# A change to a kernel

A Trainium2 kernel in raw Bass. Each change is traced through the code before it is run; then its result is given, and at the end why.

## The inputs

The reference program's inputs, by name, type and shape:

~~~text
L0_attn_x: float32 [16, 256, 128]
L0_attn_Wq: float32 [128, 128]
L0_attn_bq: float32 [128]
L0_attn_Wk: float32 [128, 128]
L0_attn_bk: float32 [128]
L0_attn_Wv: float32 [128, 128]
L0_attn_bv: float32 [128]
L0_ffn_wqkv: float32 [2, 128, 1536]
L0_ffn_q_scale: float32 [2, 64]
L0_ffn_k_scale: float32 [2, 64]
L0_ffn_wo: float32 [2, 512, 128]
L0_ffn_ln_g: float32 [2, 128]
L0_ffn_ln_b: float32 [2, 128]
L0_ffn_w1: float32 [2, 128, 682]
L0_ffn_b1: float32 [2, 682]
L0_ffn_w2: float32 [2, 341, 128]
L0_ffn_b2: float32 [2, 128]
L1_attn_W_kqv: float32 [128, 384]
L1_attn_m: float32 [16, 1, 1]
L1_ffn_Wg: float32 [8, 128]
L1_ffn_bg: float32 [8]
L1_ffn_W1: float32 [8, 64, 128]
L1_ffn_W2: float32 [8, 128, 64]
~~~

## The kernel

This version passes the check below. Parts that the changes do not touch are left out, as marked.

~~~python
import math
from contextlib import ExitStack
import numpy as np
import concourse.bass as bass
from concourse import mybir
F32 = mybir.dt.float32
ALU = mybir.AluOpType
ACT = mybir.ActivationFunctionType
AX = mybir.AxisListType
P = 128
SEQ = 256
TPS = SEQ // P
LANES = 4
BANK = 512
LN_EPS = 1e-5
LOWEST = -3.0e38
MASKED = -1.0e30
HEADS_A, HD_A = 16, 8
QUADS = HEADS_A // 4
ITERS = 6
HEADS_B, HD_B, WIN = 8, 64, 64
INNER = HEADS_B * HD_B
HID = 341
EXPERTS, RANK = 8, 64
KEYS = 3 * P
MW = P + HD_A
SIGMA = 2.75 / 4.0
LOG_AND_EXP = "natural_log_exp_and_others"
class Signals:
    def __init__(self, nc, ctx, phase):
        self.sems, self.count, self.step = {}, {}, {}
        for lane in range(LANES):
            for engine in ("pe", "act", "dve", "pool"):
                self.sems[lane, engine] = ctx.enter_context(nc.semaphore(f"{phase}_{engine}_lane{lane}"))
                self.count[lane, engine] = 0
    def of(self, lane):
        def did(name):
            engine = name.split(".")[0]
            self.count[lane, engine] += 1
            self.step[lane, name] = (self.sems[lane, engine], self.count[lane, engine])
            return self.sems[lane, engine], 1
        def at(name):
            return self.step[lane, name]
        return did, at
class Loads:
    def __init__(self, nc, ctx, name):
        self.sem, self.count = ctx.enter_context(nc.semaphore(name)), 0
    def one(self):
        self.count += 16
        return self.sem, 16
    def all(self):
        return self.sem, self.count
def interleave(programs, stagger):
    left = [[programs[n], n * stagger] for n in range(len(programs))]
    while left:
        for entry in list(left):
            if entry[1] > 0:
                entry[1] -= 1
                continue
            ended = [next(p, "end") for p in entry[0]]
            if "end" in ended:
                assert all(e == "end" for e in ended), ended
                left.remove(entry)
def bc(ap, width):
    return ap.unsqueeze(len(ap.shape)).broadcast_to([*ap.shape, width])
def bass_four_blocks(nc, io):
    n_seq = io["x"].shape[0]
    n_tiles = n_seq * TPS
    pe, act, dve, pool, sp = nc.tensor, nc.scalar, nc.vector, nc.gpsimd, nc.sync
    top = ExitStack()
    with top:
        def sb(ctx, name, shape, dt=F32):
            return ctx.enter_context(nc.sbuf_tensor(name, shape, dt))
        psum = top.enter_context(nc.psum_tensor("psum", [P, 2 * LANES, BANK], F32))
# ... lines 75 to 81 left out
        TG = min(8, n_tiles)
        def both(lane):
            return psum[:, 2 * lane:2 * lane + 2, :]
        with ExitStack() as a:
            wq, wk, wv = sb(a, "a_wq", [P, P]), sb(a, "a_wk", [P, P]), sb(a, "a_wv", [P, P])
            bq, bk, bv = sb(a, "a_bq", [P, 1]), sb(a, "a_bk", [P, 1]), sb(a, "a_bv", [P, P])
            kern2 = sb(a, "kern2", [P, n_seq * HEADS_A, P])
            colmax = sb(a, "colmax", [P, n_seq * QUADS])
            peak_row = sb(a, "peak_row", [1, P])
            inv_c, scaled_inv_c = sb(a, "inv_c", [P, 1]), sb(a, "scaled_inv_c", [P, 1])
# ... lines 92 to 116 left out
            norm_dve = top.enter_context(nc.semaphore("norm_dve"))
            norm_act = top.enter_context(nc.semaphore("norm_act"))
            n_norm = [0]
            def norm_step():
                n_norm[0] += 1
                return norm_dve, 1
# ... lines 123 to 155 left out
            def pe_kern2(lane):
# ... lines 157 to 159 left out
                exps = (turn[lane][:, 0:4 * P].rearrange("p (j m) -> p j m", j=4), raw[lane][:, 4:8, :])
                for b in range(lane, n_seq, LANES):
                    if b >= LANES:
                        pe.wait_ge(*at("dve.colmax1"))
# ... lines 164 to 192 left out
            def act_kern2(lane):
                did, at = one.of(lane)
                b0 = psum[:, 2 * lane, :]
                exps = (turn[lane][:, 0:4 * P].rearrange("p (j m) -> p j m", j=4), raw[lane][:, 4:8, :])
                for b in range(lane, n_seq, LANES):
                    act.wait_ge(*at("pe.turned"))
                    act.activation(feat[lane], b0[:, 0:SEQ], ACT.Copy).then_inc(*did("act.copied"))
# ... lines 200 to 219 left out
            def dve_kern2(lane):
                did, at = one.of(lane)
                sm = small[lane]
                for b in range(lane, n_seq, LANES):
                    yield
                    dve.wait_ge(*at("act.copied"))
# ... lines 226 to 246 left out
            def pool_kern2(lane):
                did, at = one.of(lane)
                exps = (turn[lane][:, 0:4 * P].rearrange("p (j m) -> p j m", j=4), raw[lane][:, 4:8, :])
                for b in range(lane, n_seq, LANES):
                    yield
                    yield
# ... lines 253 to 256 left out
                    for g in range(0, QUADS, 2):
# ... lines 258 to 264 left out
                        yield
            interleave([(pe_kern2(n), dve_kern2(n), act_kern2(n), pool_kern2(n)) for n in range(min(LANES, n_seq))], 2)
            peak_dve, peak_pe = top.enter_context(nc.semaphore("peak_dve")), top.enter_context(nc.semaphore("peak_pe"))
            for mark in colmax_done:
# ... lines 269 to 285 left out
            def views(lane):
                st = state[lane]
                part = turn[lane][:, 0:4 * MW].rearrange("p (j c) -> p j c", j=4)
                lin = turn[lane][:, 4 * MW:8 * MW].rearrange("p (j c) -> p j c", j=4)
                diff = raw[lane][:, :, :].rearrange("p r m -> p (r m)")[:, 0:4 * MW].rearrange("p (j c) -> p j c", j=4)
                sep = turn[lane][:, 0:2 * P].rearrange("p (j m) -> p j m", j=2)
                turned = turn[lane][:, 0:8 * P].rearrange("p (r m) -> p r m", r=8)
                rows = raw[lane][:, 5:7, :].rearrange("p r m -> p (r m)")
                return st, part, lin, diff, sep, turned, rows
            def pe_nystrom(lane):
# ... lines 296 to 298 left out
                out_of = lambda j: two[:, j // 2, MW * (j % 2):MW * (j % 2) + MW]
                for b in range(lane, n_seq, LANES):
                    if b >= LANES:
                        pe.wait_ge(*at("dve.written"))
# ... lines 303 to 314 left out
                    for g in range(QUADS):
# ... lines 316 to 346 left out
                        for j in range(4):
                            mm = pe.matmul(b1[:, j * P:(j + 1) * P], raw[lane][:, j, :], raw[lane][:, j, :], start=True, stop=True)
                        mm.then_inc(*did("pe.squared"))
                        yield
                        for k in range(ITERS):
# ... lines 352 to 398 left out
            def act_nystrom(lane):
# ... lines 400 to 402 left out
                sm = small[lane]
                for b in range(lane, n_seq, LANES):
                    act.wait_ge(*at("pe.turned"))
                    act.activation(feat[lane], b0[:, 0:SEQ], ACT.Copy).then_inc(*did("act.copied"))
# ... lines 407 to 413 left out
                    for g in range(QUADS):
# ... lines 415 to 427 left out
                        yield
                        act.wait_ge(*at("pe.squared"))
                        act.activation(st[:, :, 0:P], quarters(b1), ACT.Copy, scale=scaled_inv_c[:, 0:1]).then_inc(*did("act.state"))
                        act.wait_ge(*at("act.state"))
# ... lines 432 to 459 left out
            def dve_nystrom(lane):
# ... lines 461 to 464 left out
                v_in = v_ext[lane][:, :, :, 0:HD_A]
                for b in range(lane, n_seq, LANES):
                    yield
                    dve.wait_ge(*at("pe.projected"))
# ... lines 469 to 543 left out
            def pool_nystrom(lane):
                did, at = two_.of(lane)
                st, part, lin, diff, sep, turned, rows = views(lane)
                def half_of(g, src):
                    two_heads = pick[:, 4 + 2 * (g // 2):6 + 2 * (g // 2)]
                    return src.unsqueeze(1).broadcast_to([P, 2, P]), bc(two_heads, P)
                for b in range(lane, n_seq, LANES):
                    yield
                    yield
# ... lines 553 to 555 left out
                    for g in range(QUADS):
# ... lines 557 to 567 left out
                        pool.tensor_tensor(sep, *half_of(g, k_lm[lane][:, :]), ALU.mult).then_inc(*did("pool.k_sep"))
                        for _ in range(5):
                            yield
                        if g < QUADS - 1:
                            pool.wait_ge(*at("pe.row"))
                            pool.tensor_tensor(sep, *half_of(g + 1, q_lm[lane][:, :]), ALU.mult).then_inc(*did("pool.sep"))
                        yield
            interleave([(pe_nystrom(n), dve_nystrom(n), act_nystrom(n), pool_nystrom(n)) for n in range(min(LANES, n_seq))], 6)
        nc.all_engine_barrier()
        wqkv = [sb(top, f"b_wqkv{n}", [P, 3 * INNER]) for n in range(2)]
        wo = [sb(top, f"b_wo{n}", [P, INNER // P, P]) for n in range(2)]
        rope = [sb(top, f"b_rope{n}", [P, 4, TPS, HD_B]) for n in range(2)]
        band = sb(top, "b_band", [P, KEYS])
        minus_half = sb(top, "minus_half", [P, 2 * HEADS_B])
        f_w1 = [sb(top, f"f_w1{n}", [P, 2 * HID]) for n in range(2)]
        f_w2 = [sb(top, f"f_w2{n}", [P, 3, P]) for n in range(2)]
        f_b1 = [sb(top, f"f_b1{n}", [P, 2, 3]) for n in range(2)]
        f_b2 = [sb(top, f"f_b2{n}", [P, P]) for n in range(2)]
        f_g = [sb(top, f"f_g{n}", [P, 1]) for n in range(2)]
        f_b = [sb(top, f"f_b{n}", [P, 1]) for n in range(2)]
        c_wq, c_wk = sb(top, "c_wq", [P, P]), sb(top, "c_wk", [P, P])
        c_wv = sb(top, "c_wv", [P, P])
        c_bias = sb(top, "c_bias", [P, HEADS_A, KEYS])
        d_wg, d_bg, d_order = (sb(top, f"d_{n}", [P, EXPERTS]) for n in ("wg", "bg", "order"))
        d_w1 = sb(top, "d_w1", [P, EXPERTS * RANK])
        d_w2 = sb(top, "d_w2", [P, EXPERTS * RANK // P, P])
        x_buf = [sb(top, f"x{n}", [P, TPS, P]) for n in range(LANES)]
        feats = [sb(top, f"feat{n}", [P, SEQ]) for n in range(LANES)]
        work = [sb(top, f"work{n}", [P, 3, TPS * INNER]) for n in range(LANES)]
        q_turn = [sb(top, f"q_turn{n}", [P, HEADS_B // 2, SEQ]) for n in range(LANES)]
        k_turn = [sb(top, f"k_turn{n}", [P, HEADS_B // 2, SEQ]) for n in range(LANES)]
        values = [sb(top, f"values{n}", [P, TPS, HEADS_B, HD_B + 1]) for n in range(LANES)]
        c_values = [sb(top, f"c_values{n}", [P, TPS, HEADS_A, HD_A + 1]) for n in range(LANES)]
        small = [sb(top, f"small{n}", [P, 160]) for n in range(LANES)]
        gain = [sb(top, f"b_gain{n}", [P, 4, HD_B]) for n in range(2)]
        slope, rel, causal = sb(top, "c_slope", [P, HEADS_A]), sb(top, "c_rel", [P, KEYS]), sb(top, "c_causal", [P, KEYS])
        x_in = [Loads(nc, top, f"load_x_lane{n}") for n in range(LANES)]
        x_out = [Loads(nc, top, f"store_lane{n}") for n in range(LANES)]
        b_load = [Loads(nc, top, f"load_b{n}") for n in range(2)]
        cd_load = Loads(nc, top, "load_cd")
        for n in range(min(LANES, n_seq)):
            sp.dma_start(x_buf[n][:, :, :], x_dram[:, TPS * n:TPS * n + TPS, :]).then_inc(*x_in[n].one())
        sp.dma_start(band[:, :], io["b_band"]).then_inc(*b_load[0].one())
        for n in range(2):
            sp.dma_start(rope[n][:, :, :, :], io["b_rope"]).then_inc(*b_load[n].one())
            for dst, src in ((wqkv[n][:, :], "b_wqkv"), (gain[n][:, :, :], "b_gain"), (wo[n][:, :, :], "b_wo"),
                             (f_w1[n][:, :], "f_w1"), (f_w2[n][:, :, :], "f_w2"), (f_b1[n][:, :, :], "f_b1"),
                             (f_b2[n][:, :], "f_b2"), (f_g[n][:, :], "f_g"), (f_b[n][:, :], "f_b")):
                sp.dma_start(dst, io[src][n]).then_inc(*b_load[n].one())
        for dst, src in ((slope[:, :], "c_slope"), (rel[:, :], "c_rel"), (causal[:, :], "c_causal"), (c_wq[:, :], "c_wq"),
                         (c_wk[:, :], "c_wk"), (c_wv[:, :], "c_wv"), (d_wg[:, :], "d_wg"), (d_bg[:, :], "d_bg"),
                         (d_order[:, :], "d_order"), (d_w1[:, :], "d_w1"), (d_w2[:, :, :], "d_w2")):
            sp.dma_start(dst, io[src]).then_inc(*cd_load.one())
        zeroed = top.enter_context(nc.semaphore("zeroed"))
        tables = top.enter_context(nc.semaphore("tables"))
        dve.memset(minus_half[:, :], -0.5)
        for n in range(LANES):
            dve.memset(feats[n][64:P, 0:1], 0.0)
            dve.memset(values[n][:, :, :, HD_B:HD_B + 1], 1.0)
            mark = pool.memset(c_values[n][:, :, :, HD_A:HD_A + 1], 1.0)
        mark.then_inc(zeroed, 1)
        dve.memset(small[0][:, 64:65], 0.0).then_inc(zeroed, 1)
        for engine in (pe, act, dve, pool):
            engine.wait_ge(zeroed, 2)
        act.preload_act_table_set(LOG_AND_EXP)
        seq = Signals(nc, top, "seq")
        head_of = lambda g, j: 8 * (g % 2) + 4 * (j // 2) + 2 * (g // 2) + j % 2
        norm_of = lambda sm: (sm[:, 64:76].rearrange("p (i s) -> p i s", i=TPS), sm[:, 76:80].rearrange("p (i s) -> p i s", i=TPS),
                              sm[:, 80:82], sm[:, 82:84])
        CHUNKS = [(0, P), (P, P), (2 * P, HID - 2 * P)]
        SPANS_B, SPANS_C = [(0, P), (P + P - WIN, KEYS)], [(0, P), (P, KEYS)]
        def dve_stats(lane, src):
            did, at = seq.of(lane)
            stats_, mv, var, rs = norm_of(small[lane])
            for i in range(TPS):
                mark = dve.bn_stats(stats_[:, i, :], src[:, i, :])
            mark.then_inc(*did("dve.stats"))
            dve.wait_ge(*at("dve.stats"))
            for i in range(TPS):
                mark = dve.bn_aggr(mv[:, i, :], stats_[:, i, :])
            mark.then_inc(*did("dve.aggr"))
            dve.wait_ge(*at("dve.aggr"))
            dve.tensor_scalar(var, mv[:, :, 1], LN_EPS, None, ALU.add).then_inc(*did("dve.var"))
        def pool_rstd(lane):
            did, at = seq.of(lane)
            stats_, mv, var, rs = norm_of(small[lane])
            pool.wait_ge(*at("dve.var"))
            pool.tensor_tensor(rs, var, minus_half[:, 0:TPS], ALU.pow).then_inc(*did("pool.rstd"))
        def dve_scale(lane, dst, src):
            did, at = seq.of(lane)
            stats_, mv, var, rs = norm_of(small[lane])
            dve.wait_ge(*at("pool.rstd"))
            for i in range(TPS):
                mark = dve.tensor_scalar(dst[:, i, :], src[:, i, :], mv[:, i, 0:1], rs[:, i:i + 1], ALU.subtract, ALU.mult)
            mark.then_inc(*did("dve.scaled"))
        def dve_residual(lane, x, here, again):
            did, at = seq.of(lane)
            dve_stats(lane, here)
            yield
            dve_scale(lane, here, here)
            dve.wait_ge(*at("dve.scaled"))
            dve.tensor_tensor(x, x, here, ALU.add).then_inc(*did("dve.x"))
            if again:
                dve.wait_ge(*at("dve.x"))
                dve_stats(lane, x)
                yield
                dve_scale(lane, here, x)
            yield
        def pool_residual(lane, again):
            pool_rstd(lane)
            yield
            if again:
                pool_rstd(lane)
                yield
            yield
        def idle(n):
            for _ in range(n):
                yield
        def pe_turn(lane, here):
            did, at = seq.of(lane)
            for i in range(TPS):
                mm = pe.transpose(psum[:, 2 * lane, i * P:(i + 1) * P], here[:, i, :], ident[:, :])
            mm.then_inc(*did("pe.turned"))
        def act_turn(lane, shift):
            did, at = seq.of(lane)
            dst, bank = feats[lane], psum[:, 2 * lane, :]
            act.wait_ge(*at("pe.turned"))
            if shift:
                act.activation(dst[0:64, :], bank[0:64, 0:SEQ], ACT.Copy)
                act.activation(dst[64:P, 1:SEQ], bank[64:P, 0:SEQ - 1], ACT.Copy).then_inc(*did("act.feat"))
            else:
                act.activation(dst[:, :], bank[:, 0:SEQ], ACT.Copy).then_inc(*did("act.feat"))
        def dve_peaks(lane, h, spans, bias, ex, sm):
            did, at = seq.of(lane)
            for i, (lo, hi) in enumerate(spans):
                mark = dve.tensor_tensor_reduce(out=ex[:, lo:hi], in0=psum[:, 2 * lane + h, lo:hi], in1=bias[:, lo:hi], scale=1.0,
                                                scalar=LOWEST, op0=ALU.add, op1=ALU.max, accum_out=sm[:, 2 * h + i:2 * h + i + 1])
            mark.then_inc(*did(f"dve.peak{h}"))
        def b_views(lane):
            x_, t1, t2 = (work[lane][:, n, :].rearrange("p (i c) -> p i c", i=TPS) for n in range(3))
            ex, et = (work[lane][:, n, 0:2 * KEYS].rearrange("p (h k) -> p h k", h=2) for n in range(2))
            o_rows = work[lane][:, 2, :].rearrange("p (i c) -> p i c", i=TPS)
            o_turn = work[lane][:, 0, :].rearrange("p (c t) -> p c t", c=4)
            return x_, t1, t2, ex, et, o_rows, o_turn
        def pe_local(lane, layer, here):
            did, at = seq.of(lane)
            hT = feats[lane]
            x_, t1, t2, ex, et, o_rows, o_turn = b_views(lane)
            b0 = psum[:, 2 * lane, :]
            pe_turn(lane, here)
            yield
            pe.wait_ge(*b_load[layer].all())
            pe.wait_ge(*at("act.feat"))
            for kind in range(2):
                if kind:
                    pe.wait_ge(*at("act.turned"))
                    pe.wait_ge(*at("dve.turned"))
                for i in range(TPS):
                    pe.matmul(psum[:, 2 * lane + i, :], hT[:, i * P:(i + 1) * P], wqkv[layer][:, kind * INNER:(kind + 1) * INNER],
                              start=True, stop=True).then_inc(*did(f"pe.projected{i}"))
                yield
                yield
                yield
                for i in range(TPS):
                    pe.wait_ge(*at(f"pool.roped{i}"))
                    for c in range(4):
                        mm = pe.transpose(psum[:, 2 * lane + i, c * P:(c + 1) * P], x_[:, i, c * P:(c + 1) * P], ident[:, :])
                    mm.then_inc(*did(f"pe.turned{i}"))
                yield
            pe.wait_ge(*at("act.turned"))
            pe.wait_ge(*at("dve.turned"))
            for i in range(TPS):
                pe.matmul(psum[:, 2 * lane + i, :], hT[:, i * P:(i + 1) * P], wqkv[layer][:, 2 * INNER:3 * INNER],
                          start=True, stop=True).then_inc(*did(f"pe.projected{i}"))
            yield
            pe.wait_ge(*at("act.v"))
            pe.wait_ge(*at("dve.v"))
            pe.wait_ge(*at("pool.gap"))
            for c in range(HEADS_B // 2):
                if c:
                    pe.wait_ge(*at("dve.o"))
                for i, (lo, hi) in enumerate(SPANS_B):
                    for h in range(2):
                        rows = slice(64 * h, 64 * h + 64)
                        mm = pe.matmul(psum[:, 2 * lane + h, lo:hi], q_turn[lane][rows, c, i * P:(i + 1) * P],
                                       k_turn[lane][rows, c, i * (P - WIN):i * (P - WIN) + hi - lo], start=True, stop=True)
                        if i:
                            mm.then_inc(*did(f"pe.scored{h}"))
                yield
                for h in range(2):
                    pe.wait_ge(*at(f"act.exped{h}"))
                    for n in range(3):
                        mm = pe.transpose(psum[:, 2 * lane + h, n * P:(n + 1) * P], ex[:, h, n * P:(n + 1) * P], ident[:, :])
                    mm.then_inc(*did(f"pe.turned{h}"))
                yield
                pe.wait_ge(*at("act.et0"))
                pe.wait_ge(*at("dve.et1"))
                for h in range(2):
                    for i in range(TPS):
                        out = b0[:, 65 * (2 * h + i):65 * (2 * h + i) + 65]
                        mm = pe.matmul(out, et[:, h, i * P:(i + 1) * P], values[lane][:, 0, 2 * c + h, :], start=True, stop=(i == 0))
                        if i:
                            mm = pe.matmul(out, et[:, h, 2 * P:KEYS], values[lane][:, 1, 2 * c + h, :], start=False, stop=True)
                mm.then_inc(*did("pe.o"))
                yield
            pe.wait_ge(*at("dve.o"))
            for i in range(TPS):
                for c in range(4):
                    mm = pe.transpose(psum[:, 2 * lane + i, c * P:(c + 1) * P], o_rows[:, i, c * P:(c + 1) * P], ident[:, :])
                mm.then_inc(*did(f"pe.turned{i}"))
            yield
            pe.wait_ge(*at("act.o_turn"))
            pe.wait_ge(*at("dve.o_turn"))
            for i in range(TPS):
                for c in range(4):
                    mm = pe.matmul(b0[:, i * P:(i + 1) * P], o_turn[:, c, i * P:(i + 1) * P], wo[layer][:, c, :],
                                   start=(c == 0), stop=(c == 3))
            mm.then_inc(*did("pe.wo"))
            yield
        def act_local(lane, layer):
            did, at = seq.of(lane)
            x_, t1, t2, ex, et, o_rows, o_turn = b_views(lane)
            sm = small[lane]
            quarters = lambda bank: bank.rearrange("p (c t) -> p c t", c=4)
            act_turn(lane, True)
            yield
            for kind in range(2):
                for i in range(TPS):
                    act.wait_ge(*at(f"pe.projected{i}"))
                    act.activation(x_[:, i, :], psum[:, 2 * lane + i, :], ACT.Copy).then_inc(*did(f"act.copied{i}"))
                    act.activation(t1[:, i, :], psum[:, 2 * lane + i, :], ACT.Square).then_inc(*did(f"act.squared{i}"))
                yield
                act.wait_ge(*at("dve.clipped"))
                act.activation(sm[:, 128:144], sm[:, 16:32], ACT.Ln).then_inc(*did("act.log"))
                act.wait_ge(*at("act.log"))
                norms = (sm[:, 96:112], sm[:, 32:48])[kind]
                act.activation(norms, sm[:, 128:144], ACT.Exp, scale=-0.5).then_inc(*did("act.norm"))
                yield
                yield
                act.wait_ge(*at("pe.turned0"))
                act.activation((q_turn, k_turn)[kind][lane][:, :, 0:P], quarters(psum[:, 2 * lane, :]), ACT.Copy).then_inc(*did("act.turned"))
                yield
            act.wait_ge(*at("pe.projected0"))
            act.activation(values[lane][:, 0, :, 0:HD_B], psum[:, 2 * lane, :].rearrange("p (h d) -> p h d", d=HD_B),
                           ACT.Copy).then_inc(*did("act.v"))
            yield
            for c in range(HEADS_B // 2):
                for h in range(2):
                    eights = sm[:, 48:64].rearrange("p (i h) -> p h i", i=TPS)[:, 2 * c + h, :]
                    act.wait_ge(*at("dve.negated"))
                    for i, (lo, hi) in enumerate(SPANS_B):
                        mark = act.activation(ex[:, h, lo:hi], ex[:, h, lo:hi], ACT.Exp, bias=sm[:, 4 + 2 * h + i:5 + 2 * h + i],
                                              scale=eights[:, i:i + 1])
                    mark.then_inc(*did(f"act.exped{h}"))
                yield
                act.wait_ge(*at("pe.turned0"))
                act.activation(et[:, 0, :], psum[:, 2 * lane, 0:KEYS], ACT.Copy).then_inc(*did("act.et0"))
                yield
                yield
            act.wait_ge(*at("pe.turned0"))
            act.activation(o_turn[:, :, 0:P], quarters(psum[:, 2 * lane, :]), ACT.Copy).then_inc(*did("act.o_turn"))
            yield
            yield
        def dve_local(lane, layer, here):
            did, at = seq.of(lane)
            x_, t1, t2, ex, et, o_rows, o_turn = b_views(lane)
            sm, b0, b1 = small[lane], psum[:, 2 * lane, :], psum[:, 2 * lane + 1, :]
            quarters = lambda bank: bank.rearrange("p (c t) -> p c t", c=4)
            yield
            for kind in range(2):
                yield
                for i in range(TPS):
                    dve.wait_ge(*at(f"act.squared{i}"))
                    mark = dve.tensor_reduce(out=sm[:, 16 + HEADS_B * i:16 + HEADS_B * (i + 1)], axis=AX.X, op=ALU.add,
                                             in_=t1[:, i, :].rearrange("p (h d) -> p h d", d=HD_B))
                mark.then_inc(*did("dve.ss"))
                dve.wait_ge(*at("dve.ss"))
                dve.tensor_scalar(sm[:, 16:32], sm[:, 16:32], 1e-24, None, ALU.max).then_inc(*did("dve.clipped"))
                yield
                if kind == 0:
                    dve.wait_ge(*at("act.norm"))
                    dve.tensor_scalar(sm[:, 112:128], sm[:, 96:112], -8.0, None, ALU.mult)
                    dve.tensor_scalar(sm[:, 48:64], sm[:, 96:112], 8.0, None, ALU.mult).then_inc(*did("dve.q_scaled"))
                yield
                dve.wait_ge(*at("pe.turned1"))
                dve.tensor_copy((q_turn, k_turn)[kind][lane][:, :, P:SEQ], quarters(b1)).then_inc(*did("dve.turned"))
                yield
            dve.wait_ge(*at("pe.projected1"))
            dve.tensor_copy(values[lane][:, 1, :, 0:HD_B], b1.rearrange("p (h d) -> p h d", d=HD_B)).then_inc(*did("dve.v"))
            dve.wait_ge(*at("dve.q_scaled"))
            yield
            for c in range(HEADS_B // 2):
                for h in range(2):
                    dve.wait_ge(*at(f"pe.scored{h}"))
                    dve_peaks(lane, h, SPANS_B, band, ex[:, h, :], sm)
                minus = sm[:, 112:128].rearrange("p (i h) -> p h i", i=TPS)[:, 2 * c:2 * c + 2, :]
                pair = lambda lo: sm[:, lo:lo + 4].rearrange("p (h i) -> p h i", h=2)
                dve.wait_ge(*at("dve.peak1"))
                dve.tensor_tensor(pair(4), pair(0), minus, ALU.mult).then_inc(*did("dve.negated"))
                yield
                dve.wait_ge(*at("pe.turned1"))
                dve.tensor_copy(et[:, 1, :], b1[:, 0:KEYS]).then_inc(*did("dve.et1"))
                yield
                dve.wait_ge(*at("pe.o"))
                o = b0[:, 0:260].rearrange("p (h i e) -> p h i e", h=2, i=2)
                dve.reciprocal(pair(8), o[:, :, :, HD_B]).then_inc(*did("dve.inv"))
                dve.wait_ge(*at("dve.inv"))
                dve.tensor_tensor(o_rows[:, :, c * P:(c + 1) * P].rearrange("p i (h d) -> p h i d", h=2), o[:, :, :, 0:HD_B],
                                  bc(pair(8), HD_B), ALU.mult).then_inc(*did("dve.o"))
                yield
            dve.wait_ge(*at("pe.turned1"))
            dve.tensor_copy(o_turn[:, :, P:SEQ], quarters(b1)).then_inc(*did("dve.o_turn"))
            yield
            dve.wait_ge(*at("pe.wo"))
            dve.tensor_tensor(here, here, b0[:, 0:SEQ].rearrange("p (i d) -> p i d", i=TPS), ALU.add).then_inc(*did("dve.here"))
            yield
        def pool_local(lane, layer):
            did, at = seq.of(lane)
            x_, t1, t2, ex, et, o_rows, o_turn = b_views(lane)
            sm = small[lane]
            by_head = lambda t, i: t[:, i, :].rearrange("p (h d) -> p h d", d=HD_B)
            hh = HD_B // 2
            yield
            pool.wait_ge(tables, layer + 1)
            for kind in range(2):
                for i in range(TPS):
                    sin = rope[layer][:, 2 * kind + 1, i, :].unsqueeze(1).broadcast_to([P, HEADS_B, HD_B])
                    pool.wait_ge(*at(f"act.copied{i}"))
                    pool.tensor_tensor(by_head(t2, i)[:, :, 0:hh], by_head(x_, i)[:, :, hh:], sin[:, :, 0:hh], ALU.mult)
                    pool.tensor_tensor(by_head(t2, i)[:, :, hh:], by_head(x_, i)[:, :, 0:hh], sin[:, :, hh:],
                                       ALU.mult).then_inc(*did(f"pool.sined{i}"))
# ... lines 899 to 1007 left out
        def pool_forward(lane, layer, here):
            did, at = seq.of(lane)
            yield
            pool.wait_ge(*at("pe.shifted"))
            pool.tensor_tensor(here, here, f_b2[layer][:, :].unsqueeze(1).broadcast_to([P, TPS, P]), ALU.add).then_inc(*did("pool.biased"))
            yield
            pool_rstd(lane)
            yield
            for _ in range(5):
                yield
        def c_views(lane):
            q_t, k_t, rows = (work[lane][:, i, 2 * KEYS:2 * KEYS + SEQ] for i in range(3))
            ex = work[lane][:, 0, 0:2 * KEYS].rearrange("p (h k) -> p h k", h=2)
            exp_t = work[lane][:, 1:3, 0:2 * KEYS].rearrange("p n (h k) -> p n h k", h=2)
            return q_t, k_t, rows, ex, exp_t
# ... lines 1023 to 1140 left out
        def pool_causal(lane):
            did, at = seq.of(lane)
            q_t, k_t, rows, ex, exp_t = c_views(lane)
            yield
            pool.wait_ge(*at("act.k"))
            pool.tensor_tensor(k_turn[lane][:, :, :], k_t.unsqueeze(1).broadcast_to([P, 4, SEQ]), bc(pick[:, 0:4], SEQ),
                               ALU.mult).then_inc(*did("pool.apart"))
            yield
            yield
            for _ in range(6 * QUADS):
                yield
        def d_views(lane):
            hid, hid_t = (work[lane][:, n, :].rearrange("p (i c) -> p i c", i=TPS) for n in range(2))
            by_tile = [work[lane][:, 2, 16 * n:16 * n + 16].rearrange("p (i e) -> p i e", i=TPS) for n in range(5)]
            by_row = [work[lane][:, 2, 128 + TPS * n:128 + TPS * (n + 1)] for n in range(5)]
            return hid, hid_t, by_tile, by_row
# ... lines 1157 to 1166 left out
            mm.then_inc(*did("pe.logits"))
            yield
            pe.wait_ge(*at("dve.logits"))
            for i in range(TPS):
                mm = pe.matmul(two[:, i, :], hT[:, i * P:(i + 1) * P], d_w1[:, :], start=True, stop=True)
            mm.then_inc(*did("pe.hid"))
            yield
            yield
            pe.wait_ge(*at("dve.weighted"))
            for i in range(TPS):
                for c in range(4):
                    mm = pe.transpose(two[:, i, c * P:(c + 1) * P], hid[:, i, c * P:(c + 1) * P], ident[:, :])
            mm.then_inc(*did("pe.hid_t"))
            yield
            pe.wait_ge(*at("act.half"))
            pe.wait_ge(*at("dve.half"))
            for i in range(TPS):
                for c in range(4):
                    mm = pe.matmul(b0[:, i * P:(i + 1) * P], hid_t[:, i, c * P:(c + 1) * P], d_w2[:, c, :],
                                   start=(c == 0), stop=(c == 3))
            mm.then_inc(*did("pe.out"))
            yield
        def act_experts(lane):
            did, at = seq.of(lane)
            hid, hid_t, by_tile, (v1, v2, m_, gap, e_) = d_views(lane)
            act_turn(lane, False)
            yield
            yield
            act.wait_ge(*at("dve.gap"))
            act.activation(e_, gap, ACT.Exp).then_inc(*did("act.e"))
            act.wait_ge(*at("pe.hid"))
            act.activation(hid, both(lane), ACT.Gelu).then_inc(*did("act.hid"))
            act.preload_act_table_set(LOG_AND_EXP)
            yield
            yield
            act.wait_ge(*at("pe.hid_t"))
            act.activation(hid_t[:, 0, :], psum[:, 2 * lane, :], ACT.Copy).then_inc(*did("act.half"))
            yield
            yield
        def dve_experts(lane, here):
            did, at = seq.of(lane)
            b0 = psum[:, 2 * lane, :]
            hid, hid_t, (logits, gates, hot1, hot2, rest), (v1, v2, m_, gap, e_) = d_views(lane)
            all_tiles = lambda t: t[:, :].unsqueeze(1).broadcast_to([P, TPS, EXPERTS])
            def one_hot(dst, values, v):
                dve.tensor_tensor(dst, values, bc(v, EXPERTS), ALU.is_equal).then_inc(*did("dve.equal"))
                dve.wait_ge(*at("dve.equal"))
                dve.tensor_tensor(dst, dst, all_tiles(d_order), ALU.mult).then_inc(*did("dve.ranked"))
                dve.wait_ge(*at("dve.ranked"))
                dve.tensor_reduce(out=m_, in_=dst, axis=AX.X, op=ALU.max).then_inc(*did("dve.first"))
                dve.wait_ge(*at("dve.first"))
                dve.tensor_tensor(dst, dst, bc(m_, EXPERTS), ALU.is_equal).then_inc(*did("dve.hot"))
                dve.wait_ge(*at("dve.hot"))
            yield
            dve.wait_ge(*at("pe.logits"))
            dve.tensor_tensor(logits, b0[:, 0:TPS * EXPERTS].rearrange("p (i e) -> p i e", i=TPS), all_tiles(d_bg),
                              ALU.add).then_inc(*did("dve.logits"))
            yield
            dve.wait_ge(*at("dve.logits"))
            dve.tensor_reduce(out=v1, in_=logits, axis=AX.X, op=ALU.max).then_inc(*did("dve.v1"))
            dve.wait_ge(*at("dve.v1"))
            one_hot(hot1, logits, v1)
            dve.scalar_tensor_tensor(out=rest, in0=hot1, scalar=LOWEST, in1=logits, op0=ALU.mult, op1=ALU.add).then_inc(*did("dve.rest"))
            dve.wait_ge(*at("dve.rest"))
            dve.tensor_reduce(out=v2, in_=rest, axis=AX.X, op=ALU.max).then_inc(*did("dve.v2"))
            dve.wait_ge(*at("dve.v2"))
            one_hot(hot2, rest, v2)
            dve.tensor_tensor(gap, v2, v1, ALU.subtract).then_inc(*did("dve.gap"))
            yield
            dve.wait_ge(*at("act.e"))
            dve.tensor_scalar(m_, e_, 1.0, None, ALU.add).then_inc(*did("dve.e1"))
            dve.wait_ge(*at("dve.e1"))
            dve.reciprocal(v1, m_).then_inc(*did("dve.g1"))
            dve.wait_ge(*at("dve.g1"))
            dve.tensor_tensor(v2, e_, v1, ALU.mult).then_inc(*did("dve.g2"))
            dve.tensor_tensor(hot1, hot1, bc(v1, EXPERTS), ALU.mult)
            dve.wait_ge(*at("dve.g2"))
            dve.tensor_tensor(hot2, hot2, bc(v2, EXPERTS), ALU.mult).then_inc(*did("dve.hots"))
            dve.wait_ge(*at("dve.hots"))
            dve.tensor_tensor(gates, hot1, hot2, ALU.add).then_inc(*did("dve.gates"))
            dve.wait_ge(*at("dve.gates"))
            dve.wait_ge(*at("act.hid"))
            by_e = hid.rearrange("p i (e r) -> p i e r", r=RANK)
            dve.tensor_tensor(by_e, by_e, bc(gates, RANK), ALU.mult).then_inc(*did("dve.weighted"))
            yield
            dve.wait_ge(*at("pe.hid_t"))
            dve.tensor_copy(hid_t[:, 1, :], psum[:, 2 * lane + 1, :]).then_inc(*did("dve.half"))
            yield
            dve.wait_ge(*at("pe.out"))
            dve.tensor_scalar(here, b0[:, 0:SEQ].rearrange("p (i d) -> p i d", i=TPS), 2.0, None, ALU.mult).then_inc(*did("dve.here"))
            dve.wait_ge(*at("dve.here"))
            yield
        def pe_sequences(lane):
            did, at = seq.of(lane)
            for b in range(lane, n_seq, LANES):
                here = stream[:, TPS * b:TPS * b + TPS, :]
                yield from idle(3)
                pe.wait_ge(*at("dve.scaled"))
                for layer in range(2):
                    yield from pe_local(lane, layer, here)
                    yield from pe_forward(lane, layer, here)
                    if layer == 0:
                        pe.wait_ge(*at("dve.here"))
                yield from idle(3)
                yield from pe_causal(lane, here)
                yield from idle(3)
                yield from pe_experts(lane, here)
                yield from idle(2)
        def act_sequences(lane):
            for b in range(lane, n_seq, LANES):
                yield from idle(3)
                for layer in range(2):
                    yield from act_local(lane, layer)
                    yield from act_forward(lane, layer)
                yield from idle(3)
                yield from act_causal(lane)
                yield from idle(3)
                yield from act_experts(lane)
                yield from idle(2)
        def dve_sequences(lane):
            did, at = seq.of(lane)
            for b in range(lane, n_seq, LANES):
                x, here = x_buf[lane][:, :, :], stream[:, TPS * b:TPS * b + TPS, :]
                dve.wait_ge(*x_in[lane].all())
                dve.memset(feats[lane][64:P, 0:1], 0.0)
                if b == 0:
                    for n in range(2):
                        dve.wait_ge(*b_load[n].all())
                        dve.tensor_tensor(rope[n][:, :, :, :], rope[n][:, :, :, :],
                                          gain[n][:, :, :].unsqueeze(2).broadcast_to([P, 4, TPS, HD_B]), ALU.mult).then_inc(tables, 1)
                yield from dve_residual(lane, x, here, True)
                for layer in range(2):
                    yield from dve_local(lane, layer, here)
                    if layer == 0 and b == 0:
                        dve.wait_ge(*cd_load.all())
                        for h in range(HEADS_A):
                            mark = dve.scalar_tensor_tensor(out=c_bias[:, h, :], in0=rel[:, :], scalar=slope[:, h:h + 1],
                                                            in1=causal[:, :], op0=ALU.mult, op1=ALU.add)
                        mark.then_inc(tables, 1)
                    yield from dve_forward(lane, layer, here)
                dve.wait_ge(*at("dve.here"))
                yield from dve_residual(lane, x, here, True)
                yield from dve_causal(lane, here)
                dve.wait_ge(*at("dve.written"))
                yield from dve_residual(lane, x, here, True)
                yield from dve_experts(lane, here)
                yield from dve_residual(lane, x, here, False)
                sp.wait_ge(*at("dve.x"))
                sp.dma_start(out_dram[:, TPS * b:TPS * b + TPS, :], x).then_inc(*x_out[lane].one())
                if b + LANES < n_seq:
                    after = b + LANES
                    sp.wait_ge(*x_out[lane].all())
                    sp.dma_start(x, x_dram[:, TPS * after:TPS * after + TPS, :]).then_inc(*x_in[lane].one())
        def pool_sequences(lane):
            for b in range(lane, n_seq, LANES):
                here = stream[:, TPS * b:TPS * b + TPS, :]
                yield from pool_residual(lane, True)
                for layer in range(2):
                    yield from pool_local(lane, layer)
                    yield from pool_forward(lane, layer, here)
                yield from pool_residual(lane, True)
                yield from pool_causal(lane)
                yield from pool_residual(lane, True)
                yield from idle(6)
                yield from pool_residual(lane, False)
        interleave([(pe_sequences(n), dve_sequences(n), act_sequences(n), pool_sequences(n)) for n in range(min(LANES, n_seq))], 3)
        for n in range(min(LANES, n_seq)):
            sp.wait_ge(*x_out[n].all())
def layouts(inputs):
    a = {k: np.asarray(v) for k, v in inputs.items()}
    f = np.float32
    def rows(v):
        return np.ascontiguousarray(np.broadcast_to(v, (P, *v.shape)))
    t = {"x": a["L0_attn_x"], "ident": np.eye(P, dtype=f)}
    t["a_wq"], t["a_wk"], t["a_wv"] = a["L0_attn_Wq"].T, a["L0_attn_Wk"].T, a["L0_attn_Wv"].T
    t["a_bq"], t["a_bk"] = a["L0_attn_bq"][:, None], a["L0_attn_bk"][:, None]
    t["a_bv"] = rows(a["L0_attn_bv"])
    in_row = (np.arange(P)[:, None] % 32) // HD_A == np.arange(4)[None]
    t["pick"] = np.concatenate([in_row, 0.5 * in_row], 1).astype(f)
    t["b_wqkv"] = a["L0_ffn_wqkv"]
    t["b_wo"] = a["L0_ffn_wo"].reshape(2, INNER // P, P, P).transpose(0, 2, 1, 3)
    half = np.arange(0, HD_B, 2, dtype=f)
    inv_freq = (1.0 / f(10000.0) ** (half / f(HD_B))).astype(f)
    pos = np.arange(SEQ, dtype=f)
    freqs = pos[:, None] * inv_freq[None, :]
    freqs = np.concatenate([freqs, freqs], -1)
    base = (half + f(0.4 * HD_B)) / f(1.4 * HD_B)
    power = (pos - SEQ // 2) / f(WIN // 2)
    scale = base[None, :] ** power[:, None]
    scale = np.concatenate([scale, scale], -1).astype(f)
    sign = np.concatenate([-np.ones(HD_B // 2), np.ones(HD_B // 2)]).astype(f)
    cos, sin = np.cos(freqs), np.sin(freqs) * sign
    rope = np.stack([cos * scale, sin * scale, cos / scale, sin / scale])
    t["b_rope"] = rope.reshape(4, TPS, P, HD_B).transpose(2, 0, 1, 3).astype(f)
    def rotated(v):
        return np.concatenate([v[..., HD_B // 2:], v[..., :HD_B // 2]], -1)
    qs, ks = a["L0_ffn_q_scale"], a["L0_ffn_k_scale"]
    gain = np.stack([qs, rotated(qs), ks, rotated(ks)], 1)
    t["b_gain"] = np.broadcast_to(gain[:, None], (2, P, 4, HD_B))
    q = np.arange(P)[:, None]
    delta = np.concatenate([q - np.arange(P)[None], q + P - np.arange(SEQ)[None]], 1)
    t["b_band"] = np.where((delta < 0) | (delta > WIN), MASKED, 0.0).astype(f)
    t["f_w1"] = a["L0_ffn_w1"]
    w2 = np.zeros((2, 3 * P, P), f)
    w2[:, :HID] = a["L0_ffn_w2"]
    t["f_w2"] = w2.reshape(2, 3, P, P).transpose(0, 2, 1, 3)
    b1 = np.zeros((2, 2, 3 * P), f)
    b1[:, :, :HID] = a["L0_ffn_b1"].reshape(2, 2, HID)
    t["f_b1"] = b1.reshape(2, 2, 3, P).transpose(0, 3, 1, 2)
    t["f_b2"] = np.broadcast_to(a["L0_ffn_b2"][:, None], (2, P, P))
    t["f_g"], t["f_b"] = a["L0_ffn_ln_g"][:, :, None], a["L0_ffn_ln_b"][:, :, None]
    w = a["L1_attn_W_kqv"]
    t["c_wk"], t["c_wq"], t["c_wv"] = w[:, 0:P], w[:, P:2 * P], w[:, 2 * P:]
    t["c_slope"] = rows(a["L1_attn_m"].reshape(HEADS_A))
    t["c_rel"] = (-delta).astype(f)
    t["c_causal"] = np.where(delta < 0, MASKED, 0.0).astype(f)
    t["d_wg"], t["d_bg"] = a["L1_ffn_Wg"].T, rows(a["L1_ffn_bg"])
    t["d_w1"] = a["L1_ffn_W1"].reshape(EXPERTS * RANK, P).T
    t["d_w2"] = a["L1_ffn_W2"].transpose(0, 2, 1).reshape(4, P, P).transpose(1, 0, 2)
    t["d_order"] = rows(np.arange(EXPERTS, 0, -1).astype(f))
    return {k: np.ascontiguousarray(v) for k, v in t.items()}
def kernel(**inputs):
    import concourse.bacc as bacc
    from concourse.bass_utils import run_bass_kernel_spmd
    arrays = layouts(inputs)
    nc = bacc.Bacc("TRN2", target_bir_lowering=False, num_devices=1)
    io = {n: nc.dram_tensor(f"in_{n}", v.shape, mybir.dt.from_np(v.dtype), kind="ExternalInput").ap() for n, v in arrays.items()}
    io["out"] = nc.dram_tensor("out", arrays["x"].shape, F32, kind="ExternalOutput").ap()
    bass_four_blocks(nc, io)
    run = run_bass_kernel_spmd(nc, [{f"in_{n}": v for n, v in arrays.items()}], core_ids=[0])
    return run.results[0]["out"]
~~~

## The check

Each version is built for the chip and then run in the instruction-level simulator with its race detector on. The run must end, and the outputs must be finite and agree with the reference within bounds. A version can fail by a data race, a semaphore race, a deadlock, NaN or inf, wrong values, a read of memory that it has not written, or a refusal by the build. The simulator fills memory that was never written with NaN and refuses most reads of bytes that still belong to an earlier tile. The race detector takes semaphore waits and drains, with what follows from them, as order. Queue order serves between TensorE's matmuls and transposes, except in the row-tile case below; on another engine it does not order a compute instruction's write after an earlier compute instruction's read, whatever the distance. It also counts as data races, when nothing orders them, two engines on one PSUM bank and 32-partition quadrant, reads included; two matmuls from different row tiles of one tiling mode into one bank and quadrant; and two Pool instructions in which different Q7 cores both read or both write the same 16 partitions, the cores being counted from each operand's start partition. A wait on an engine's compute instruction covers its earlier compute instructions. Most reads of SBUF or PSUM bytes last written under another tensor's name are refused, padding included.

## Change 1, to the kernel above

~~~diff
--- before.py
+++ after.py
@@ -1329,7 +1329,7 @@
                 yield from pool_residual(lane, True)
                 yield from idle(6)
                 yield from pool_residual(lane, False)
-        interleave([(pe_sequences(n), dve_sequences(n), act_sequences(n), pool_sequences(n)) for n in range(min(LANES, n_seq))], 3)
+        interleave([(pe_sequences(n), dve_sequences(n), act_sequences(n), pool_sequences(n)) for n in range(min(LANES, n_seq))], 0)
         for n in range(min(LANES, n_seq)):
             sp.wait_ge(*x_out[n].all())
 def layouts(inputs):
~~~

### Trace

1. The diff has one hunk. The last `interleave([...], 3)` becomes `interleave([...], 0)`. It changes the initial counters `n * stagger` from 0, 3, 6, 9 to 0, 0, 0, 0. No buffer, bank, shape or semaphore is renamed. Only the order in which the four lanes of the `seq` phase enter the engine queues changes.

2. Rounds by hand. Before: rounds 1 to 3 issued lane 0 alone, and lane 1 began in round 4. After: round 1 issues lane 0's pe, dve, act and pool steps, then the same for lanes 1, 2 and 3. A middle round r holds step r of every lane, and all lanes end together when their sequence counts are equal. `entry[1] > 0` is never true. The assertion on `ended` compares the four programs of one lane, whose yield counts do not depend on stagger.

3. Could an `at(name)` now resolve to another count? `Signals` keys `count` and `step` by lane. Within one lane, steps still run pe, dve, act, pool, round after round. For example, lane 2's pe `idle(3)` ends just as before relative to its own dve residual, so `at("dve.scaled")` returns the same pair. The numbers are identical.

4. Could the in-order queues now form a cycle? Each `at` wait names an increment already emitted, so its producer stands earlier in emission order, whatever the lane mix. That order is a topological order over all queues, lane-local waits included. What remains is waits by bare number.

5. The bare waits printed in the lanes' programs are `pool.wait_ge(tables, layer + 1)`, values 1 and 2. Lane 0's first dve step emits `b_load[n].all()` waits, then two rope multiplies, each incrementing `tables`. That step comes before all four lanes' `pool_local`, which starts after `pool_residual`. Lane 0 is still first in `left`, so lanes 1 to 3 follow it on DVE. The third increment follows `c_bias` in lane 0 after layer 0's `dve_local`; it depends only on `cd_load`, which SP started beforehand. No cycle appears.

6. Is shared data ready for lanes that now start sooner? `rope` is read by Pool behind `tables`. `band` is read by DVE after lane 0's `b_load` waits in the same queue; a queue wait holds what follows. PE repeats `b_load[layer].all()` in each `pe_local`. `minus_half` is covered by `zeroed` reaching 2. `c_bias` is written before layer 0's `dve_forward` of lane 0, and every lane's causal block is many rounds later; how `dve_causal` waits is left out.

7. Do lanes collide in memory? Lane n owns banks 2n and 2n+1: 0/1, 2/3, 4/5, 6/7. `x_buf`, `feats`, `work`, `q_turn`, `k_turn`, `values`, `c_values` and `small` are per lane, and `stream` is sliced by b. Simultaneous phases therefore touch different banks. In local scoring, the two 64-row tiles write banks 2n and 2n+1 separately.

8. Did a lane borrow ordering from waits that another lane happened to issue in between? The printed same-engine reuses were tested. In `dve_residual`, the second stats pass waits `dve.x`, which covers the earlier mv and rs reads. In `act_local`, the second Ln over 128:144 follows `dve.clipped`, and DVE had waited `act.norm`. In `dve_local`, rewriting 0:4 for the next c follows `pe.scored0`, behind PE's wait on `dve.o`. In experts, rewriting v2 follows `act.e`, behind `dve.gap`; `dve.hots` covers the unmarked hot1 multiply. Each closes inside its lane.

9. Activation tables: lanes now reach Gelu in the same rounds. Lane 0 issues Exp, Gelu and a preload, then lane 1 does the same. The Trainium skill's ScalarE page says that the back end puts a load before each activation that needs one, and every printed Gelu is followed by the preload, so the set is right for the next lane's Exp.

10. SP: with equal lanes, the stores come in lane order. Each `sp.wait_ge(*at("dve.x"))` names an emitted increment. A refill waits `x_out[lane].all()` on a per-lane semaphore, so no two lanes' DMA increments mix. The refill of lane 0 precedes lane 1's store wait; this delays but cannot block for ever.

11. Weighing: the riskiest altered accesses are lanes 1 to 3 reading `rope` early, closed by the `tables` wait, and hidden borrowed ordering, which every printed reuse refutes. Left-out bodies such as `dve_causal` and `act_forward` keep a small doubt. The forecast is a pass with altered timing.

Verdict before the run: it passes the check (chance of passing: 92 in 100).

### Result

The version failed with a data race.

~~~text
PsumBankConflict: PSUM bank conflict (core 0): PE WRITE(psum) and the earlier Activation READ(psum) both use PSUM bank 7, partitions 0-31, and nothing orders them: the earlier instruction is Activation instruction #1916 and engine PE is only synchronized with Activation instructions through #1915.
Prior Instruction I-17778 : ACT Activation out=[dt.float32@work3_set+1536:[[3072, 128], [1, 512]]] in=[dt.float32@psum_set+3584:[[4096, 128], [1, 512]], 0, 1, 0] func=ActivationFunctionType.Square  update:S[seq_act_lane3]++1
Current Instruction I-17918 :  PE Matmult wait:S[seq_pool_lane3]>=8 out=[dt.float32@psum_set+3584:[[4096, 128], [1, 128]]] in=[dt.float32@ident_set:[[128, 128], [1, 128]], dt.float32@work3_set+512:[[3072, 128], [1, 128]]] start_tensor_calc=True stop_tensor_calc=True is_transpose=True tile_size=(128, 128) tile_position=(0, 0) 
~~~

## Trying a fix

PE transposes 128 columns into bank 7 (offset 3584 = 7 * 512, lane 3, i = 1) behind `seq_pool_lane3` >= 8. ACT #1916 is the `act.squared1` read of that bank. In `act_local`, `act.copied1` precedes it, so the order through #1915 likely ends at that copy. `pe_local` waits only `pool.roped{i}`; the printed Pool wait names `act.copied{i}`, not the Square behind it. Stagger 3 let PE pass later waits of other lanes first. With stagger 0, lane 3's Square is the last of its round's ACT work, so no later lane's copy covers it. The new 0 sets this off; the missing edge is older. The patch has PE wait for `act.squared{i}` before each tile's transposes, for both kinds. Waiting there also covers bank 6 and leaves Pool free. The other printed bank reuses in `pe_local` and `pe_experts` name or imply their readers.

~~~diff
--- before.py
+++ after.py
@@ -731,4 +731,5 @@
                 for i in range(TPS):
                     pe.wait_ge(*at(f"pool.roped{i}"))
+                    pe.wait_ge(*at(f"act.squared{i}"))
                     for c in range(4):
                         mm = pe.transpose(psum[:, 2 * lane + i, c * P:(c + 1) * P], x_[:, i, c * P:(c + 1) * P], ident[:, :])
~~~

The Square is emitted in ACT's step 2 and PE asks in step 5, so `at` returns the current kind's count. It depends only on `pe.projected{i}` and earlier ACT work, all emitted before, so no cycle arises. Each lane's ACT increments are in order on one semaphore, and no count changes. The remaining risk is a second borrowed order in the left-out forward or causal bodies, which this first conflict would have hidden. Chance of passing: 77 in 100.

The patched version passed the check.

The run confirms that waiting for `act.squared{i}` in `pe_local` closes the reported conflict and that nothing it hid fails the check; the patched version was not run on a chip. The patch cures the fault and leaves the stagger at 0. It gives up only the overlap of PE's transposes with ACT's Square on one bank, which is not allowed. The Pool waits behind `pool.roped{i}` stand partly in left-out lines; the message shows that for lane 3 they did not order the second tile's Square before PE's transposes.

## Why change 1 failed

The deciding rule is the check's: two engines on one PSUM bank and 32-partition quadrant need an order, reads included. The Trainium skill's PSUM page says that such an overlap on the chip raises `PSUM_COLLISION` and corrupts reads, so a chip is exposed too, though only when timing makes them overlap (not run).

With stagger 3, other lanes supplied the order. For `kind` 0, if lane 3 squares in round R, it transposes in R+3. In R+2, lane 1's PE waits `act.turned` and lane 0's waits `act.et0`, both issued by ACT in R+1.

The trace in hindsight. Step 8 asked the right question, whether a lane "borrow[s] ordering from waits that another lane happened to issue in between". Its list tested only same-engine reuses and never the PSUM hand-over from ACT back to PE. Its "Each closes inside its lane" holds for the reuses it lists, but step 11 widened that to "every printed reuse refutes", which is false. Step 7 cleared collisions between lanes and between the two 64-row tiles of local scoring; this conflict is between two engines of one lane.

Listing the readers of `psum[:, 2 * lane + i, :]` before PE rewrites it gives two ACT instructions. DVE waits for the second one's mark in `dve_local`, but the failing version's `pe_local` waits for neither that mark nor a later DVE mark before the transposes. Step 4's argument that every `at` names an emitted increment excludes cycles, but shows nothing about missing waits.

To carry over. When a change alters how independent lanes interleave on shared queues, check for each PSUM bank and quadrant that waits, direct or through other engines, order the next access after every earlier access by another engine in the new interleaving. Where one engine reads a bank twice, that order must reach the second read. An order that stays inside the lane holds for any interleaving; one borrowed from another lane has to be checked again.
